# A change to a kernel

A Trainium2 kernel in raw Bass. Each change is traced through the code before it is run; then its result is given, and at the end why.

## The inputs

From the reference program:

~~~python
kernel_name = 'mk_hybrid_d1_jaxref_r8_27d63e'
~~~

The reference program's inputs, by name, type and shape:

~~~text
L0_attn_a_x: float32 [1, 2048, 128]
L0_attn_a_qkv_w: float32 [384, 128]
L0_attn_a_qkv_b: float32 [384]
L0_attn_a_proj_w: float32 [128, 128]
L0_attn_a_proj_b: float32 [128]
L0_attn_b_w_qkv: float32 [384, 128]
L0_attn_b_w_proj: float32 [128, 128]
L0_attn_b_b_proj: float32 [128]
L0_ffn_W_r: float32 [128, 128]
L0_ffn_W_k: float32 [128, 128]
L0_ffn_W_v: float32 [128, 128]
L0_ffn_mu_r: float32 [128]
L0_ffn_mu_k: float32 [128]
~~~

## The kernel

This version passes the check below. Parts that the changes do not touch are left out, as marked.

~~~python
from contextlib import ExitStack
import concourse.bass as bass
from concourse import mybir
ALU = mybir.AluOpType
ACT = mybir.ActivationFunctionType
AX = mybir.AxisListType
F32 = mybir.dt.float32
BF16 = mybir.dt.bfloat16
P = 128
N = 2048
C = 128
H = 16
D = C // H
NT = N // P
CHUNKS = 4
TPC = NT // CHUNKS
# ... lines 17 to 24 stand in the diff
SL = 64
S_MAX = 32
# ... lines 27 to 50 stand in the diff
B_PAIR = 0
B_RING = 4
B_OUT = 7
B_XT = 2
B_K, B_Q, B_V = 4, 5, 6
B_HT, B_R, B_KV, B_CTX = 0, 1, 2, 3
W_COLS = {}
for _name, _n in (("qkv", 3 * C), ("qkv_b", 3 * C), ("proj", C), ("proj_b", C), ("lin_qkv", 3 * C), ("lin_proj", C),
                  ("lin_proj_b", C), ("r", C), ("k", C), ("v", C), ("mu", 2)):
    W_COLS[_name] = (sum(n for _, n in W_COLS.values()), _n)
# ... lines 61 to 80 stand in the diff
    with ctx:
        def sb(name, shape, dt):
            return ctx.enter_context(nc.sbuf_tensor(name, shape, dt))
        def sem(name):
            return ctx.enter_context(nc.semaphore(name))
        ps = ctx.enter_context(nc.psum_tensor("ps", [P, 8, 512], F32))
# ... lines 87 to 90 left out
        stats = sb("stats", [P, TPC, 6], F32)
        mv = sb("mv", [P, CHUNKS, TPC, 2], F32)
        ve = sb("ve", [P, TPC], F32)
        neghalf = sb("neghalf", [P, TPC], F32)
        negone = sb("negone", [P, 1], F32)
        rstd = sb("rstd", [P, CHUNKS, TPC], F32)
        shift = sb("shift", [P, CHUNKS, TPC], F32)
        xn = sb("xn", [P, 2, TPC, C], F32)
# ... lines 99 to 108 stand in the diff
        first_raw = sb("first_raw", [P, 3104 + 4 * 512], F32)
        first = first_raw[:, 0:(4 + CHUNKS + POOL_K) * 512].rearrange("p (a t c) -> p a t c", t=TPC, c=C)
        qn = qn_raw[:, :].bitcast(BF16).rearrange("p (t h s) -> p t h s", t=NT, h=H)
        kn = kn_raw[:, :].bitcast(BF16).rearrange("p (t h s) -> p t h s", t=NT, h=H)
        kn_rows = kn_raw[:, :].bitcast(BF16).rearrange("p (t s) -> p t s", t=NT)
        qn_rows = qn_raw[:, :].bitcast(BF16).rearrange("p (t s) -> p t s", t=NT)
        kraw, krot, ktmp, qtmp = (first[:, m] for m in range(4))
        qraw, kraw_pool = first[:, 4:4 + CHUNKS], first[:, 4 + CHUNKS:]
        probs = kn_raw[:, 0:PROBS * 512].rearrange("p (b n) -> p b n", b=PROBS)
        at = PROBS * 512
        ot = kn_raw[:, at:at + 2 * 512].rearrange("p (b n) -> p b n", b=2)
# ... lines 120 to 122 left out
        proj = first_raw[:, 4640:5152]
        def wcol(name, a=0, b=None):
            at, n = W_COLS[name]
            return w[:, at + a:at + (n if b is None else b)]
        ident = kc[:, K_IDENT:K_IDENT + P]
# ... lines 128 to 131 left out
        qt = qn_raw[:, N + 4:2 * N + 4]
# ... lines 133 to 140 left out
        kn3 = late[:, 0:1024].rearrange("p (b t c) -> p b t c", b=2, t=TPC)
        vn3 = late[:, 1024:1024 + 2 * TPC * 132].rearrange("p (b t c) -> p b t c", b=2, t=TPC)
# ... lines 143 to 158 left out
        ht_s = sem("ht_ready")
# ... lines 160 to 165 left out
        q_split = sem("q_split")
# ... lines 167 to 174 left out
        kt_used = sem("keys_stored")
# ... lines 176 to 181 left out
        ring_s = sem("ring_ready")
        ring_used = sem("ring_used")
        pv_s = sem("sums_step_done")
        ot_s = sem("sums_stored")
        attn_s = sem("attn_ready")
# ... lines 187 to 191 left out
        sg_s, kr_s = sem("gate_ready"), sem("relu_ready")
        ks_s = sem("square_ready")
        xf_s = sem("ffn_added")
        q3_s, kv3_s = sem("lin_q_ready"), sem("lin_kv_ready")
        q3a_s, kv3a_s = sem("lin_q_stored"), sem("lin_kv_stored")
# ... lines 197 to 200 left out
        lt_s = sem("lin_out_turned")
        lta_s = sem("lin_out_stored")
        lp_s = sem("lin_proj_ready")
# ... lines 204 to 218 stand in the diff
        def _(sp):
            xv = x_in.rearrange("(t p) c -> p t c", p=P)
            ov = out.rearrange("(t p) c -> p t c", p=P)
            sp.dma_start(x[:, 0:TPC, :], xv[:, 0:TPC, :]).then_inc(x_in_s[0], 16)
            sp.dma_start(kc[:, :], k_in).then_inc(k_s, 16)
            sp.dma_start(w[:, 0:W_FIRST], w_in[:, 0:W_FIRST]).then_inc(w1_s, 16)
            for i in range(1, CHUNKS):
# ... lines 226 to 234 stand in the diff
            for n in range(UNITS):
                sp.wait_ge(max_s, n + 1)
                if n >= 2:
# ... lines 238 to 244 stand in the diff
                sp.dma_start(ov[:, i * TPC:(i + 1) * TPC, :], x[:, i * TPC:(i + 1) * TPC, :]).then_inc(out_s, 16)
            sp.wait_ge(out_s, 16 * CHUNKS)
        @block.gpsimd
        def _(pool):
# ... lines 249 to 304 left out
            def stack_q(i):
                pool.wait_ge(qv_taken, 2 * i + 1)
                link(rotate(qraw[:, i], i, 0))
                split(qraw[:, i], qn[:, i * TPC:(i + 1) * TPC], (0, 8, S_C), (16, 24), S_C + 8).then_inc(q_split, 1)
# ... lines 309 to 324 left out
            for i in range(CHUNKS):
                pool.wait_ge(qv_taken, 2 * i + 2)
                for g in range(QUADS):
                    at = 16 * (g % 2)
                    v = vt[:, i * TPC:(i + 1) * TPC, HQ * g:HQ * g + HQ, at:at + D]
                    bias = wcol("qkv_b", 2 * C + 32 * g, 2 * C + 32 * g + 32).rearrange("p (h d) -> p h d", h=HQ)
# ... lines 331 to 339 stand in the diff
                                   ALU.subtract).then_inc(max_s, 1)
            for i in range(1, CHUNKS):
# ... lines 342 to 350 stand in the diff
            pool.tensor_tensor(x[:, :, :], x[:, :, :], pb, ALU.add).then_inc(xb_s, 1)
            def scale_sums(m):
                pool.wait_ge(ring_used, ring(("sums", m)))
                v = turned.rearrange("p (t h b s) -> p t h b s", t=TPC, h=HQ, b=2)
                minus = negone[:, :].unsqueeze(1).unsqueeze(1).broadcast_to([P, TPC, HQ, 2])
                link(pool.tensor_tensor(rsum[:, :, :, :], v[:, :, :, :, D], minus, ALU.pow))
                for b in range(2):
                    at = 32 * (2 * (m % 2) + b)
                    ins = pool.tensor_tensor(attn[:, :, at:at + 32].rearrange("p t (h d) -> p t h d", h=HQ),
# ... lines 360 to 377 stand in the diff
            pool.wait_ge(xn_s, 3 * CHUNKS)
            pb = wcol("lin_proj_b").unsqueeze(1).broadcast_to([P, NT, C])
            pool.tensor_tensor(x[:, :, :], x[:, :, :], pb, ALU.add).then_inc(xb_s, 1)
# ... lines 381 to 383 left out
        def _(act):
            def store_ht(q, dst, bank=B_OUT):
                act.wait_ge(xt_s, q + 1)
                act.activation(dst, ps[:, bank, :], ACT.Copy).then_inc(ht_s, 1)
# ... lines 388 to 400 left out
            def store_qv(i):
                act.wait_ge(qv_mm, 2 * i + 1)
                act.activation(qraw[:, i], ps[:, B_Q, :].rearrange("p (t c) -> p t c", t=TPC),
                               ACT.Copy).then_inc(qv_taken, 1)
                act.wait_ge(qv_mm, 2 * i + 2)
                act.wait_ge(zeros_s, 2)
                to = vt[:, i * TPC:(i + 1) * TPC, :, :].rearrange("p t (a b h) s -> p (t a) b h s", a=2, b=2)
# ... lines 408 to 411 left out
            def repeats(i):
# ... lines 413 to 415 left out
                for to, of in ((16, 0), (24, 8), (S_C + 8, 0)):
                    last = act.activation(k[:, :, :, to:to + D], k[:, :, :, of:of + D], ACT.Copy)
                last.then_inc(dups_s, 1)
            def keys_of(bank, g, i):
                src = ps[:, bank, :].bitcast(BF16).rearrange("p (a n) -> p a n", a=2)
                return act.activation(kb[:, 2 * g:2 * g + 2, i * CW:(i + 1) * CW], src, ACT.Copy)
            def first_keys(i):
                act.wait_ge(kt_s, i + 1)
# ... lines 424 to 430 stand in the diff
            act.memzero(vt[:, NT // 2:, :, :]).then_inc(zeros_s, 1)
            apply_norm(0)
            apply_norm(1)
# ... lines 434 to 453 left out
            def store_beside(key):
                what, n = key[:2]
                act.wait_ge(ring_s, ring(key))
                of = ps[:, bank(key), :]
                if what == "sums":
                    if n == 0:
                        act.wait_ge(q_split, CHUNKS)
                    ins = act.activation(turned, of, ACT.Copy)
                elif what == "att":
                    ins = act.activation(attT, of, ACT.Copy)
# ... lines 464 to 472 stand in the diff
                    key = ("scores", n, kt, h)
                    act.wait_ge(ring_s, ring(key))
                    j = g * HQ + h
                    if h == 0 and g >= PROBS // HQ:
                        act.wait_ge(pv_s, g - PROBS // HQ + 1)
                    act.activation(probs[:, j % PROBS, :], ps[:, bank(key), :], ACT.Exp,
                                   scale=SCALE).then_inc(ring_used, 1)
                    if h == 1 and kt == STORE_SUMS_STEP and n >= 1 and n % 2 == 0:
# ... lines 481 to 488 stand in the diff
                            late_ht(1 if job == "ht" else 2, i)
            def late_ht(norm, i):
                dst = ht0 if norm == 2 else ht1
                if (norm, i) == (1, 0):
                    act.wait_ge(stacks_s[(UNITS - 1) % 2], turned_by(UNITS - 1, 0))
                store_ht(NORMS.index((norm, i)), dst[:, 1 + i * CW:1 + (i + 1) * CW], B_OUT if norm == 3 else B_HT)
            def gate_r(i):
                act.wait_ge(r_s, i + 1)
                if i >= 2:
                    act.wait_ge(xf_s, i - 1)
                act.activation(sg[:, i % 2, :], ps[:, B_R, :], ACT.Tanh, scale=0.5).then_inc(sg_s, 1)
            for key in start_keys:
                if key == start_keys[EARLY]:
                    repeats(CHUNKS - 1)
                    first_keys(CHUNKS - 1)
                act.wait_ge(ring_s, ring(key))
                keys_of(bank(key), *key[1:]).then_inc(ring_used, 1)
            for n in range(UNITS):
                for kt in range(STEPS):
# ... lines 508 to 513 stand in the diff
            def ffn(i):
                q = CHUNKS + i
                act.wait_ge(kk_s, q + 1)
# ... lines 517 to 523 left out
                act.wait_ge(xf_s, q - 1)
                act.activation(sg[:, i % 2, :], ps[:, 3 * (i % 2), :], ACT.Tanh, scale=0.5).then_inc(sg_s, 1)
            def store_att3(i):
                act.wait_ge(lt_s, i + 1)
                act.activation(att3[:, i % 2, :], ps[:, 4 + i % 2, :], ACT.Copy).then_inc(lta_s, 1)
# ... lines 529 to 547 left out
        def _(pe):
            pe.wait_ge(k_s, 16)
            pe.wait_ge(identb_s, 1)
            def turn_xn(q, bank=B_OUT, free=None):
# ... lines 552 to 555 left out
                for t in range(TPC):
                    last = pe.transpose(ps[:, bank, t * P:(t + 1) * P], xn[:, q % 2, t, :], ident)
                last.then_inc(xt_s, 1)
            def qkv(i, part):
                if part == 0:
                    pe.wait_ge(ht_s, i + 1)
                    if i == 0:
                        pe.wait_ge(w1_s, 16)
                bank, m, free, ready = ((B_K, 1, k_taken, k_mm), (B_Q, 0, qv_taken, qv_mm),
                                        (B_V, 2, qv_taken, qv_mm))[part]
                if i >= 1:
                    pe.wait_ge(free, i if part == 0 else 2 * i - 2 + part)
                for t in range(TPC):
                    tile = i * TPC + t
                    last = pe.matmul(ps[:, bank, t * C:(t + 1) * C], ht0[:, 1 + tile * P:1 + (tile + 1) * P],
                                     wcol("qkv", m * C, (m + 1) * C), start=True, stop=True)
                last.then_inc(ready, 1)
            def turn_keys(bank, g, i):
                dst = ps[:, bank, :].bitcast(BF16)
                for a in range(2):
                    for t in range(TPC):
                        src = kn_rows[:, i * TPC + t, 2 * SL * (2 * g + a):2 * SL * (2 * g + a + 1)]
                        at = a * CW + t * P
                        last = pe.transpose(dst[:, at:at + P], src, identb[:, :])
                return last
            def first_keys(i):
                pe.wait_ge(dups_s, i + 1)
                if i == 0:
                    pe.wait_ge(pads_s, 1)
                else:
                    pe.wait_ge(kt_used, i)
                turn_keys(B_OUT, 0, i).then_inc(kt_s, 1)
            def first_queries():
# ... lines 589 to 596 stand in the diff
                turn_xn(i, B_XT + i % 2, i - 1)
            for i in range(2):
                first_turn(i)
# ... lines 600 to 605 left out
            for part in range(3):
                qkv(2, part)
            def ring_free(key):
                if ring(key, 1 - SCORE_BANKS) > 0:
# ... lines 610 to 651 stand in the diff
                last.then_inc(ring_s, 1)
            def project(key):
                pe.wait_ge(ring_used, ring(("att", key[1])))
                ring_free(key)
                for t in range(TPC):
                    last = pe.matmul(ps[:, bank(key), t * P:(t + 1) * P], attT[:, t * P:(t + 1) * P],
                                     wcol("proj"), start=True, stop=True)
                last.then_inc(ring_s, 1)
            def do_beside(key):
                what, n = key[:2]
                if what == "sums":
                    turn_sums(n)
                elif what == "att":
                    turn_attn(key)
                else:
                    project(key)
# ... lines 668 to 679 stand in the diff
                if g >= LAG:
                    sums(g - LAG, 0)
                scores(n, kt, (0, 1))
                if ahead < UNITS * STEPS:
# ... lines 684 to 687 left out
                if ahead + 1 < UNITS * STEPS:
                    u = (ahead + 1) // STEPS
                    if (ahead + 1) % STEPS == 0:
                        pe.wait_ge(queries_s[u % 2], turned_by(u, 1))
# ... lines 692 to 699 stand in the diff
                    for m, (z, at, wt) in enumerate(groups):
                        last = pe.matmul(ps[:, bank, t * width:(t + 1) * width], z[:, at + t * P:at + (t + 1) * P],
                                         wt, start=(m == 0), stop=(m == len(groups) - 1))
                return last
            def products_rk(q, i, r_bank, k_bank):
                pe.wait_ge(mix_s, 2 * q + 1)
                pe.matmul(ps[:, k_bank, :], wcol("k"), xk[:, i % 2, :], start=True, stop=True).then_inc(kk_s, 1)
                pe.wait_ge(mix_s, 2 * q + 2)
                natural(r_bank, ((xr[:, i % 2, :], 0, wcol("r")),)).then_inc(r_s, 1)
            def late_job(job, i):
                if job == "ht":
                    if i == 0:
                        pe.wait_ge(pair_used, 2 * UNITS * STEPS)
                    elif i == CHUNKS - 1:
                        pe.wait_ge(q3a_s, 2)
                    turn_xn(NORMS.index((1, i)), B_HT)
                elif job == "rk":
                    if i >= 1:
                        pe.wait_ge(sg_s, i)
                        pe.wait_ge(xf_s, i)
                    if i == CHUNKS - 1:
                        pe.wait_ge(kv3a_s, 2)
                    products_rk(i, i, B_R, B_KV)
                elif job == "v":
                    pe.wait_ge(ks_s, i + 1)
                    natural(B_KV, ((ks[:, i % 2, :], 0, wcol("v")),)).then_inc(v_s, 1)
                elif job == "ht3":
# ... lines 727 to 749 stand in the diff
                        last = pe.matmul(ps[:, B_CTX, 0:C + 1], kn3[:, i % 2, t, :], vn3[:, i % 2, t, 0:C + 1],
                                         start=(i == 0 and t == 0), stop=(i == CHUNKS - 1 and t == TPC - 1))
                    last.then_inc(ctx_s, 1)
            items = iter(start_keys)
            def turn_next():
                key = next(items)
                ring_free(key)
# ... lines 757 to 780 stand in the diff
            pe.wait_ge(w2_s, 16)
            pe.wait_ge(ring_used, RING0)
            for n in range(UNITS):
                for kt in range(STEPS):
                    step(n, kt)
            for g in range(UNITS * STEPS - LAG, UNITS * STEPS):
                for half in range(2):
# ... lines 788 to 803 stand in the diff
                b = 3 * (i % 2)
                if i >= 2:
                    pe.wait_ge(sg_s, q - 1)
                    pe.wait_ge(ks_s, q - 1)
                products_rk(q, i, b, b + 1)
            def ffn_v(i):
                q = CHUNKS + i
                pe.wait_ge(ks_s, q + 1)
                pe.wait_ge(xf_s, q - 1)
                natural(2 + 3 * (i % 2), ((ks[:, i % 2, :], 0, wcol("v")),)).then_inc(v_s, 1)
            pe.wait_ge(ctxm_s, 1)
            def lin_out(i):
                if i >= 2:
                    pe.wait_ge(ln_s, i - 1)
                for t in range(TPC):
                    last = pe.matmul(ps[:, 2 * (i % 2) + t // 2, (t % 2) * 256:(t % 2) * 256 + C + H],
                                     qt[:, i * CW + t * P:i * CW + (t + 1) * P], ctxm, start=True, stop=True)
                last.then_inc(lo_s, 1)
            def lin_turn(i):
# ... lines 823 to 825 left out
                for t in range(TPC):
                    last = pe.transpose(ps[:, 4 + i % 2, t * P:(t + 1) * P], at3[:, i % 2, t, :], ident)
# ... lines 828 to 858 left out
        def _(dve):
# ... lines 860 to 943 left out
            stack_k(0)
            stack_first_q()
            for i in range(1, DVE_K):
# ... lines 947 to 953 stand in the diff
                                      ps[:, B_PAIR + 2 * pr:B_PAIR + 2 * pr + 2, :],
                                      AX.X, ALU.max).then_inc(pair_used, 1)
                if s == STEPS - 1:
                    put_max(n)
            def put_max(n):
                dve.wait_ge(pair_used, 2 * (n + 1) * STEPS)
                if n >= 2:
# ... lines 961 to 967 stand in the diff
                link(dve.reciprocal(rsum[:, :, :, :], v[:, :, :, :, D]))
                for b in range(2):
                    at = 32 * (2 * (m % 2) + b)
                    ins = dve.tensor_tensor(attn[:, :, at:at + 32].rearrange("p t (h d) -> p t h d", h=HQ),
                                            v[:, :, :, b, 0:D],
                                            rsum[:, :, :, b].unsqueeze(3).broadcast_to([P, TPC, HQ, D]), ALU.mult)
                ins.then_inc(attn_s, 1)
            def add_last_proj():
                dve.wait_ge(last_s, 2)
                dve.wait_ge(xb_s, 1)
                tiles = x[:, (CHUNKS - 1) * TPC:CHUNKS * TPC, :]
# ... lines 979 to 989 stand in the diff
                dve.wait_ge(stacks_s[(UNITS - 1) % 2], turned_by(UNITS - 1, 0))
                dve.memset(ht1[:, 0:1], 0.0)
                dve.memset(vn3[:, :, :, C:C + 1], 1.0).then_inc(late_s, 1)
                dve.wait_ge(late_s, 1)
            def mix(q, i):
                dve.wait_ge(ht_s, NORMS.index((1 if q < CHUNKS else 3, i)) + 1)
# ... lines 996 to 1001 left out
                dve.scalar_tensor_tensor(xk[:, i % 2, :], diff, wcol("mu", 1, 2), before_, ALU.mult,
                                         ALU.add).then_inc(mix_s, 1)
                dve.scalar_tensor_tensor(xr[:, i % 2, :], diff, wcol("mu", 0, 1), before_, ALU.mult,
                                         ALU.add).then_inc(mix_s, 1)
            def gate_add(q, i, bank):
                t = slice(i * TPC, (i + 1) * TPC)
                dve.wait_ge(sg_s, q + 1)
                dve.wait_ge(v_s, q + 1)
                late_link(dve.scalar_tensor_tensor(vs, sg[:, i % 2, :], 1.0, ps[:, bank, :], ALU.add, ALU.mult))
                dve.scalar_tensor_tensor(x[:, t, :], vs.rearrange("p (t c) -> p t c", t=TPC), 0.5, x[:, t, :],
                                         ALU.mult, ALU.add).then_inc(xf_s, 1)
                dve.wait_ge(xf_s, q + 1)
            def late_job(job, i):
                if job == "constants":
                    late_constants()
                elif job == "stats":
                    ln_stats(i, NORMS[i][1], late_link)
                elif job == "apply":
                    ln_apply(i, NORMS[i][1])
                elif job == "mix":
                    mix(i, i)
                elif job == "square":
                    dve.wait_ge(kk_s, i + 1)
                    if i >= 2:
                        dve.wait_ge(v_s, i - 1)
                    late_link(dve.tensor_scalar(kr, ps[:, B_KV, :], 0.0, None, ALU.max))
# ... lines 1028 to 1068 stand in the diff
            heads = block_mask.rearrange("p (h d) -> p h d", h=H)[:, :, 0]
            dve.tensor_scalar(ctxm[:, C:C + H], heads, ksum, None, ALU.mult).then_inc(ctxm_s, 1)
            def lin_scale(i):
                dve.wait_ge(lo_s, i + 1)
# ... lines 1073 to 1082 left out
            def lin_add(i):
# ... lines 1084 to 1087 left out
                dve.tensor_tensor(x[:, t, :], x[:, t, :], ps[:, 6, :].rearrange("p (t c) -> p t c", t=TPC),
                                  ALU.add).then_inc(lx_s, 1)
# ... lines 1090 to 1136 left out
~~~

## The check

Each version is built for the chip and then run in the instruction-level simulator with its race detector on. The run must end, and the outputs must be finite and agree with the reference within bounds. A version can fail by a data race, a semaphore race, a deadlock, NaN or inf, wrong values, a read of memory that it has not written, or a refusal by the build. The simulator fills memory that was never written with NaN and refuses most reads of bytes that still belong to an earlier tile.

## Change 1, to the kernel above

~~~diff
--- before.py
+++ after.py
@@ -17,8 +17,11 @@
 CW = N // CHUNKS
 QUADS = 4
 HQ = H // QUADS
-UNITS = CHUNKS * QUADS
-STEPS = NT
+QW = CW // 2
+UT = TPC // 2
+UNITS = CHUNKS * QUADS * 2
+STEPS = NT // 2
+TOTAL = UNITS * STEPS
 LN_EPS = 1e-5
 Z_EPS = 2.0 ** -23
 SCALE = float(D) ** -0.5
@@ -27,24 +30,21 @@
 S_C = 40
 SCORE_BANKS = 3
 PROBS = 12
-LEAD = STEPS + 4
+LEAD = STEPS + 3
 LAG = 2
 SUMS_STEP = 2
 STORE_SUMS_STEP = LAG - 1
-ATT_STEP = 8
-PROJ_STEP = 10
-LATE_PE = {-1: [("ht", 0)], 0: [("ht", 1)], 1: [("rk", 0)], 2: [("v", 0), ("ht", 2)], 3: [("rk", 1)], 4: [("v", 1)],
-           5: [("ht3", 0)], 6: [("rk", 2)], 7: [("v", 2)], 9: [("qkv3", 0)], 11: [("ht3", 1)], 12: [("ht3", 2)]}
-LATE_ACT = {-1: [("ht", 0)], 0: [("ht", 1)], 1: [("gate", 0)], 2: [("ht", 2)], 3: [("gate", 1)],
-            5: [("ht3", 0)], 6: [("gate", 2)], 11: [("ht3", 1)], 12: [("ht3", 2)]}
-LATE_DVE = {-3: [("stats", 4), ("apply", 4)], -2: [("stats", 5), ("apply", 5)],
-            -1: [("constants", 0), ("mix", 0), ("stats", 6)], 0: [("mix", 1), ("apply", 6)], 1: [("square", 0)],
-            2: [("add", 0), ("stats", 7)], 3: [("mix", 2), ("square", 1), ("apply", 7)], 4: [("add", 1), ("stats", 8)],
-            6: [("square", 2), ("apply", 8)], 7: [("add", 2), ("stats", 9)], 9: [("apply", 9), ("qkv3", 0)]}
-QKV3 = {i: "kvq" for i in range(CHUNKS)}
-QKV3[CHUNKS - 2] = "kqv"
+LATE_PE = {7: [("ht", 0)], 8: [("ht", 1)], 9: [("rk", 0)], 10: [("v", 0), ("ht", 2)], 11: [("rk", 1)], 12: [("v", 1)],
+           13: [("ht3", 0), ("rk", 2)], 14: [("v", 2)]}
+LATE_ACT = {7: [("ht", 0)], 8: [("ht", 1)], 9: [("gate", 0)], 10: [("ht", 2)], 11: [("gate", 1)],
+            13: [("ht3", 0), ("gate", 2)]}
+LATE_DVE = {5: [("stats", 4), ("apply", 4)], 6: [("stats", 5), ("apply", 5)],
+            7: [("constants", 0), ("mix", 0), ("stats", 6)], 8: [("mix", 1), ("apply", 6)], 9: [("square", 0)],
+            10: [("add", 0), ("stats", 7)], 11: [("mix", 2), ("square", 1), ("apply", 7)], 12: [("add", 1), ("stats", 8)],
+            13: [("square", 2), ("apply", 8)], 14: [("add", 2), ("stats", 9)], 15: [("apply", 9)]}
 NORMS = [(0, i) for i in range(CHUNKS)] + [(which, i) for which in (1, 2) for i in range(CHUNKS - 1)]
 NORMS += [(1, CHUNKS - 1), (2, CHUNKS - 1)] + [(3, i) for i in range(CHUNKS)]
+HT_FREE = ((2, 0), (2, 2), (1, 3), (2, 3))
 ACT_NORMS = (0, 3)
 POOL_K = 2
 DVE_K = CHUNKS - POOL_K
@@ -61,20 +61,26 @@
 W_TOTAL = sum(n for _, n in W_COLS.values())
 W_FIRST = 6 * C
 K_COS, K_SIN, K_IDENT, K_BLOCK, K_TOTAL = 0, 64, 128, 256, 384
-def beside(n, kt):
-    if kt == SUMS_STEP and n > 0 and n % 2 == 0:
-        return [("sums", n // 2 - 1)]
-    if kt == ATT_STEP and n % QUADS == 0 and n > 0:
-        return [("att", n)]
-    if kt == PROJ_STEP and n % QUADS == 0 and n > 0:
-        return [("proj", n)]
+def chunk_of(n):
+    return n // (2 * QUADS)
+def quad_of(n):
+    return 2 * (n // QUADS % 2) + n % 2
+def half_of(n):
+    return n // 2 % 2
+def first_tile(n):
+    return TPC * chunk_of(n) + UT * half_of(n)
+def beside(n, s):
+    if s == SUMS_STEP and n > 0 and n % QUADS == 0:
+        return [("sums", n // QUADS - 1)]
+    if n % (2 * QUADS) == 1 and n > 1 and s in (0, 2):
+        return [("att" if s == 0 else "proj", n // (2 * QUADS))]
     return []
-LAST_ITEM = ("att", UNITS)
+LAST_ITEM = ("att", CHUNKS)
 def ring_places():
     keys = []
     for n in range(UNITS):
-        for kt in range(STEPS):
-            keys += [("scores", n, kt, h) for h in range(HQ)] + beside(n, kt)
+        for s in range(STEPS):
+            keys += [("scores", n, s, h) for h in range(HQ)] + beside(n, s)
     return keys + [LAST_ITEM]
 def build(nc, x_in, w_in, k_in, out):
     ctx = ExitStack()
@@ -99,10 +105,10 @@
         ht0 = sb("ht0", [P, N + 1], F32)
         kb = sb("kb", [P, H // 2, N], BF16)
         vt = sb("vt", [P, NT, H, 32], F32)
-        qa = sb("qa", [P, 2, HQ // 2, CW], BF16)
-        qb = sb("qb", [P, 2, HQ // 2, CW], BF16)
-        mpart = sb("mpart", [P, 2, TPC, HQ, TPC], F32)
-        negm = sb("negm", [P, 2, TPC, HQ], F32)
+        qa = sb("qa", [P, 2, HQ // 2, QW], BF16)
+        qb = sb("qb", [P, 2, HQ // 2, QW], BF16)
+        mpart = sb("mpart", [P, 2, UT, HQ, CHUNKS], F32)
+        negm = sb("negm", [P, 2, UT, HQ], F32)
         rsum = sb("rsum", [P, TPC, HQ, 2], F32)
         qn_raw = sb("qn_raw", [P, NT * H * SL // 2], F32)
         kn_raw = sb("kn_raw", [P, NT * H * SL // 2], F32)
@@ -204,15 +210,15 @@
         lx_s = sem("lin_added")
         out_s = sem("out_written")
         block = ctx.enter_context(nc.Block())
-        start_keys = [("keys", g, i) for g in range(1, QUADS) for i in range(CHUNKS - 1)]
+        start_keys = [("keys", 1, i) for i in range(CHUNKS - 1)]
         EARLY = len(start_keys)
-        start_keys += [("keys", g, CHUNKS - 1) for g in range(1, QUADS)]
+        start_keys += [("keys", 1, CHUNKS - 1)] + [("keys", g, i) for g in range(2, QUADS) for i in range(CHUNKS)]
         RING0 = len(start_keys)
         place = {key: i for i, key in enumerate(start_keys + ring_places())}
         def ring(key, plus=1):
             return place[key] + plus
         def turned_by(n, first):
-            return 16 * TPC * sum(m % 2 == n % 2 for m in range(first, n + 1))
+            return 16 * UT * sum(m % 2 == n % 2 for m in range(first, n + 1))
         def bank(key):
             return B_RING + place[key] % SCORE_BANKS
         @block.sync
@@ -226,9 +232,9 @@
                 sp.dma_start(x[:, i * TPC:(i + 1) * TPC, :], xv[:, i * TPC:(i + 1) * TPC, :]).then_inc(x_in_s[i], 16)
             sp.dma_start(w[:, W_FIRST:], w_in[:, W_FIRST:]).then_inc(w2_s, 16)
             def turn_queries(dst, done, n):
-                g = n % QUADS
-                for t in range(TPC):
-                    rows = qn_rows[:, TPC * (n // QUADS) + t, SL * HQ * g:SL * HQ * (g + 1)]
+                g = quad_of(n)
+                for t in range(UT):
+                    rows = qn_rows[:, first_tile(n) + t, SL * HQ * g:SL * HQ * (g + 1)]
                     sp.dma_start_transpose(dst[:, n % 2, :, t * P:(t + 1) * P], rows).then_inc(done[n % 2], 16)
             sp.wait_ge(q_split, 1)
             turn_queries(qa, queries_s, 1)
@@ -238,7 +244,7 @@
                     sp.wait_ge(ring_used, ring(("scores", n - 2, STEPS - 1, HQ - 1)))
                 turn_queries(qb, stacks_s, n)
                 if n + 2 < UNITS:
-                    sp.wait_ge(q_split, (n + 2) // QUADS + 1)
+                    sp.wait_ge(q_split, chunk_of(n + 2) + 1)
                     turn_queries(qa, queries_s, n + 2)
             for i in range(CHUNKS):
                 sp.wait_ge(xf_s, CHUNKS + i + 1)
@@ -331,9 +337,9 @@
                     ins = pool.tensor_tensor(v, v, bias.unsqueeze(1).broadcast_to([P, TPC, HQ, D]), ALU.add)
                 ins.then_inc(values_s, 1)
             def put_max(n):
-                q = n % QUADS
+                q = quad_of(n)
                 pool.wait_ge(neg_s, n + 1)
-                tiles = slice(TPC * (n // QUADS), TPC * (n // QUADS) + TPC)
+                tiles = slice(first_tile(n), first_tile(n) + UT)
                 slot = qn[:, tiles, HQ * q:HQ * q + HQ, S_MAX]
                 link(pool.tensor_copy(slot, negm[:, n % 2]))
                 pool.tensor_tensor(qn[:, tiles, HQ * q:HQ * q + HQ, S_MAX + 1], negm[:, n % 2], slot,
@@ -342,9 +348,8 @@
                 pool.wait_ge(q_split, i)
                 if i == 1:
                     pool.wait_ge(split_s, CHUNKS)
+                put_max(i - 1)
                 stack_q(i)
-                if i == 1:
-                    put_max(0)
             pool.wait_ge(w2_s, 16)
             pool.wait_ge(xn_s, CHUNKS)
             pb = wcol("proj_b").unsqueeze(1).broadcast_to([P, NT, C])
@@ -360,18 +365,17 @@
                                              v[:, :, :, b, 0:D],
                                              rsum[:, :, :, b].unsqueeze(3).broadcast_to([P, TPC, HQ, D]), ALU.mult)
                 ins.then_inc(attn_s, 1)
-            def add_proj(n):
-                pool.wait_ge(ring_used, ring(("proj", n)))
+            def add_proj(i):
+                pool.wait_ge(ring_used, ring(("proj", i + 1)))
                 pool.wait_ge(xb_s, 1)
-                i = n // QUADS - 1
                 tiles = x[:, i * TPC:(i + 1) * TPC, :]
                 pool.tensor_tensor(tiles, tiles, proj.rearrange("p (t c) -> p t c", t=TPC), ALU.add).then_inc(x1_s, 1)
             for n in range(UNITS):
-                if n % 2 == 0 and n > 0:
-                    scale_sums(n // 2 - 1)
                 if n % QUADS == 0 and n > 0:
-                    add_proj(n)
-                if n + 1 < UNITS:
+                    scale_sums(n // QUADS - 1)
+                if n % (2 * QUADS) == 1 and n > 1:
+                    add_proj(n // (2 * QUADS) - 1)
+                if CHUNKS - 1 <= n + 1 < UNITS:
                     put_max(n + 1)
             for q in range(CHUNKS, 3 * CHUNKS):
                 root(q)
@@ -424,7 +428,7 @@
                 keys_of(B_OUT, 0, i).then_inc(kt_used, 1)
             def first_queries():
                 act.wait_ge(q0t_s, 1)
-                src = ps[:, B_PAIR, :].bitcast(BF16).rearrange("p (a n) -> p a n", a=2)
+                src = ps[:, B_PAIR, 0:QW].bitcast(BF16).rearrange("p (a n) -> p a n", a=2)
                 act.activation(qa[:, 0, :, :], src, ACT.Copy).then_inc(q0_s, 1)
             def first_ht(i):
                 store_ht(i, ht0[:, 1 + i * CW:1 + (i + 1) * CW], B_XT + i % 2)
@@ -464,9 +468,10 @@
                 else:
                     ins = act.activation(proj, of, ACT.Copy)
                 ins.then_inc(ring_used, 1)
-            def store_sums(m):
-                act.wait_ge(pv_s, (2 * m + 2) * STEPS)
-                act.activation(ot[:, m % 2, :], ps[:, B_OUT, :], ACT.Copy).then_inc(ot_s, 1)
+            def store_sums(two):
+                act.wait_ge(pv_s, (2 * two + 2) * STEPS)
+                cols = slice(QW * (two % 2), QW * (two % 2) + QW)
+                act.activation(ot[:, two // 2 % 2, cols], ps[:, B_OUT, cols], ACT.Copy).then_inc(ot_s, 1)
             def step(n, kt):
                 g = n * STEPS + kt
                 for h in range(HQ):
@@ -481,8 +486,8 @@
                         store_sums(n // 2 - 1)
                 for key in beside(n, kt):
                     store_beside(key)
-                if n >= UNITS - 2:
-                    for job, i in LATE_ACT.get((n - UNITS + 1) * STEPS + kt, ()):
+                if g >= TOTAL - NT:
+                    for job, i in LATE_ACT.get(g - TOTAL + NT, ()):
                         if job == "gate":
                             gate_r(i)
                         else:
@@ -508,6 +513,8 @@
                     step(n, kt)
             store_sums(UNITS // 2 - 1)
             store_beside(LAST_ITEM)
+            late_ht(2, 1)
+            late_ht(2, 2)
             late_ht(1, CHUNKS - 1)
             gate_r(CHUNKS - 1)
             late_ht(2, CHUNKS - 1)
@@ -589,8 +596,8 @@
                 pe.wait_ge(q_split, 1)
                 dst = ps[:, B_PAIR, :].bitcast(BF16)
                 for a in range(2):
-                    for t in range(TPC):
-                        at = a * CW + t * P
+                    for t in range(UT):
+                        at = a * QW + t * P
                         last = pe.transpose(dst[:, at:at + P], qn_rows[:, t, 2 * SL * a:2 * SL * (a + 1)], identb[:, :])
                 last.then_inc(q0t_s, 1)
             def first_turn(i):
@@ -610,42 +617,38 @@
                     pe.wait_ge(ring_used, ring(key, 1 - SCORE_BANKS))
             def max_scores(g, pr):
                 n, s = divmod(g, STEPS)
-                j, t = divmod(s, TPC)
+                j, t = divmod(s, UT)
                 if g > 0:
                     pe.wait_ge(pair_used, 2 * g - 1 + pr)
                 for odd in range(2):
                     rows = slice(SL * odd, SL * odd + SL)
                     last = pe.matmul(ps[:, B_PAIR + 2 * pr + odd, :], qa[rows, n % 2, pr, t * P:(t + 1) * P],
-                                     kb[rows, 2 * (n % QUADS) + pr, j * CW:(j + 1) * CW], start=True, stop=True)
+                                     kb[rows, 2 * quad_of(n) + pr, j * CW:(j + 1) * CW], start=True, stop=True)
                 last.then_inc(pair_s, 1)
             def sums(g, half):
-                n, kt = divmod(g, STEPS)
+                n, s = divmod(g, STEPS)
+                opens = n % 2 == 0 and s == 0 and half == 0
+                if opens and n >= 4:
+                    pe.wait_ge(ot_s, n // 2 - 1)
                 if half == 0:
-                    if kt == 0 and n >= 1 and n % 2 == 0:
-                        pe.wait_ge(ot_s, n // 2)
-                    pe.wait_ge(ring_used, ring(("scores", n, kt, HQ - 1)))
-                opens, closes = kt == 0 and n % 2 == 0, kt == STEPS - 1 and n % 2 == 1
-                if opens or closes:
-                    if half == 1:
-                        return
-                    cols = slice(0, CW)
-                else:
-                    cols = slice(half * (CW // 2), (half + 1) * (CW // 2))
+                    pe.wait_ge(ring_used, ring(("scores", n, s, HQ - 1)))
+                cols = slice(QW * half_of(n), QW * half_of(n) + QW)
                 for h in range(HQ):
                     j = g * HQ + h
-                    last = pe.matmul(ps[32 * h:32 * h + 32, B_OUT, cols], vt[:, kt, HQ * (n % QUADS) + h, :],
-                                     probs[:, j % PROBS, cols], start=opens, stop=closes)
-                if cols.stop == CW:
+                    last = pe.matmul(ps[32 * h:32 * h + 32, B_OUT, cols], vt[:, 2 * s + half, HQ * quad_of(n) + h, :],
+                                     probs[:, j % PROBS, half * QW:(half + 1) * QW], start=opens,
+                                     stop=(n % 2 == 1 and s == STEPS - 1 and half == 1))
+                if half == 1:
                     last.then_inc(pv_s, 1)
             def turn_sums(m):
                 key = ("sums", m)
-                pe.wait_ge(ot_s, m + 1)
+                pe.wait_ge(ot_s, 2 * m + 2)
                 ring_free(key)
                 for t in range(TPC):
                     last = pe.transpose(ps[:, bank(key), t * P:(t + 1) * P], ot[:, m % 2, t * P:(t + 1) * P], ident)
                 last.then_inc(ring_s, 1)
             def turn_attn(key):
-                pe.wait_ge(attn_s, key[1] // 2)
+                pe.wait_ge(attn_s, 2 * key[1])
                 ring_free(key)
                 for t in range(TPC):
                     last = pe.transpose(ps[:, bank(key), t * P:(t + 1) * P], attn[:, t, :], ident)
@@ -668,12 +671,18 @@
             def scores(n, kt, heads):
                 if kt == 0 and heads[0] == 0:
                     pe.wait_ge(stacks_s[n % 2], turned_by(n, 0))
-                for h in heads:
-                    key = ("scores", n, kt, h)
-                    ring_free(key)
-                    rows = slice(SL * (h % 2), SL * (h % 2) + SL)
-                    pe.matmul(ps[:, bank(key), :], kb[rows, 2 * (n % QUADS) + h // 2, kt * P:(kt + 1) * P],
-                              qb[rows, n % 2, h // 2, :], start=True, stop=True).then_inc(ring_s, 1)
+                for half in range(2):
+                    for h in heads:
+                        key = ("scores", n, kt, h)
+                        if half == 0:
+                            ring_free(key)
+                        rows = slice(SL * (h % 2), SL * (h % 2) + SL)
+                        tile = 2 * kt + half
+                        last = pe.matmul(ps[:, bank(key), half * QW:(half + 1) * QW],
+                                         kb[rows, 2 * quad_of(n) + h // 2, tile * P:(tile + 1) * P],
+                                         qb[rows, n % 2, h // 2, :], start=True, stop=True)
+                        if half == 1:
+                            last.then_inc(ring_s, 1)
             def step(n, kt):
                 g = n * STEPS + kt
                 ahead = g + LEAD
@@ -692,8 +701,8 @@
                     max_scores(ahead + 1, 0)
                 for key in beside(n, kt):
                     do_beside(key)
-                if n >= UNITS - 2:
-                    for job in LATE_PE.get((n - UNITS + 1) * STEPS + kt, ()):
+                if g >= TOTAL - NT:
+                    for job in LATE_PE.get(g - TOTAL + NT, ()):
                         late_job(*job)
             def natural(bank, groups, width=P):
                 for t in range(TPC):
@@ -727,23 +736,22 @@
                     if i >= 1:
                         pe.wait_ge(q3a_s, 3 if i == CHUNKS - 1 else 1)
                     turn_xn(NORMS.index((2, i)), B_HT)
-                elif job == "qkv3":
+                elif job in ("q3", "k3", "v3"):
                     ffns = CHUNKS if i >= CHUNKS - 2 else CHUNKS - 1
-                    pe.wait_ge(ht_s, NORMS.index(((2, 0), (2, 2), (1, 3), (2, 3))[i]) + 1)
+                    pe.wait_ge(ht_s, NORMS.index(HT_FREE[i] if job == "q3" else (2, i)) + 1)
                     at = 1 + i * CW
-                    for what in QKV3[i]:
-                        if what == "q":
-                            pe.matmul(ps[:, B_HT, :], wcol("lin_qkv", 0, C), ht0[:, at:at + CW], start=True,
-                                      stop=True).then_inc(q3_s, 1)
-                            continue
-                        if what == "k":
-                            if i >= 1:
-                                pe.wait_ge(kv3a_s, i)
-                            pe.wait_ge(sg_s, ffns)
-                        else:
-                            pe.wait_ge(xf_s, ffns)
-                        m, bank = (1, B_R) if what == "k" else (2, B_KV)
-                        natural(bank, ((ht0, at, wcol("lin_qkv", m * C, (m + 1) * C)),)).then_inc(kv3_s, 1)
+                    if job == "q3":
+                        pe.matmul(ps[:, B_HT, :], wcol("lin_qkv", 0, C), ht0[:, at:at + CW], start=True,
+                                  stop=True).then_inc(q3_s, 1)
+                        return
+                    if job == "k3":
+                        if i >= 1:
+                            pe.wait_ge(kv3a_s, i)
+                        pe.wait_ge(sg_s, ffns)
+                    else:
+                        pe.wait_ge(xf_s, ffns)
+                    m, to = (1, B_R) if job == "k3" else (2, B_KV)
+                    natural(to, ((ht0, at, wcol("lin_qkv", m * C, (m + 1) * C)),)).then_inc(kv3_s, 1)
                 else:
                     pe.wait_ge(kv3a_s, i + 1)
                     for t in range(TPC):
@@ -757,24 +765,34 @@
                 turn_keys(bank(key), *key[1:]).then_inc(ring_s, 1)
             pe.wait_ge(q0_s, 1)
             pe.wait_ge(ht_s, CHUNKS)
-            KEYS_AT = (0, 5, 11)
             for s in range(LEAD):
-                if s < STEPS and s % TPC == 0:
-                    pe.wait_ge(kt_used, s // TPC + 1)
+                if s < STEPS and s % UT == 0:
+                    pe.wait_ge(kt_used, s // UT + 1)
                 if s == STEPS:
                     pe.wait_ge(queries_s[1], turned_by(1, 1))
+                if s >= STEPS and s % UT == 0:
+                    pe.wait_ge(ring_used, ring(("keys", 1, (s - STEPS) // UT)))
                 for pr in range(2):
                     max_scores(s, pr)
-                if s in KEYS_AT:
-                    first_keys(1 + KEYS_AT.index(s))
-                if 1 <= s <= 3:
-                    qkv(3, s - 1)
-                if s == KEYS_AT[1]:
+                if s == 0:
+                    first_keys(1)
+                    qkv(3, 0)
+                elif s == 1:
+                    qkv(3, 1)
+                    qkv(3, 2)
+                elif s == 2:
+                    first_keys(2)
+                elif s == 3:
                     pe.wait_ge(k_taken, CHUNKS)
                     pe.wait_ge(qv_taken, 2 * CHUNKS)
-                if KEYS_AT[1] <= s < KEYS_AT[2] + RING0 - EARLY:
                     turn_next()
-                    if s < KEYS_AT[1] + EARLY - (KEYS_AT[2] - KEYS_AT[1]):
+                elif s <= 5:
+                    turn_next()
+                    if s == 5:
+                        first_keys(3)
+                else:
+                    turn_next()
+                    if s >= 7:
                         turn_next()
             max_scores(LEAD, 0)
             pe.wait_ge(values_s, CHUNKS)
@@ -788,16 +806,19 @@
                     sums(g, half)
             pe.wait_ge(ot_s, UNITS // 2)
             for t in range(TPC):
-                last = pe.transpose(ps[:, B_OUT, t * P:(t + 1) * P], ot[:, (UNITS // 2 - 1) % 2, t * P:(t + 1) * P], ident)
+                last = pe.transpose(ps[:, B_OUT, t * P:(t + 1) * P], ot[:, (UNITS // 4 - 1) % 2, t * P:(t + 1) * P], ident)
             last.then_inc(last_s, 1)
+            late_job("q3", 0)
             do_beside(LAST_ITEM)
+            late_job("k3", 0)
             pe.wait_ge(ring_used, ring(LAST_ITEM))
             for t in range(TPC):
                 last = pe.matmul(ps[:, B_OUT, t * P:(t + 1) * P], attT[:, t * P:(t + 1) * P], wcol("proj"),
                                  start=True, stop=True)
             last.then_inc(last_s, 1)
-            for job, i in (("qkv3", 1), ("ctx", 0), ("ht", 3), ("ctx", 1), ("rk", 3), ("v", 3), ("qkv3", 2),
-                           ("ht3", 3), ("ctx", 2), ("qkv3", 3), ("ctx", 3)):
+            for job, i in (("ht3", 1), ("v3", 0), ("ht3", 2), ("ctx", 0), ("q3", 1), ("k3", 1), ("v3", 1), ("ht", 3), ("ctx", 1),
+                           ("rk", 3), ("v", 3), ("k3", 2), ("q3", 2), ("v3", 2), ("ht3", 3), ("ctx", 2), ("k3", 3), ("v3", 3),
+                           ("q3", 3), ("ctx", 3)):
                 late_job(job, i)
             def ffn_rk(i):
                 q = CHUNKS + i
@@ -947,7 +968,7 @@
                 stack_k(i)
             def take_max(g):
                 n, s = divmod(g, STEPS)
-                j, t = divmod(s, TPC)
+                j, t = divmod(s, UT)
                 for pr in range(2):
                     dve.wait_ge(pair_s, 2 * g + pr + 1)
                     dve.tensor_reduce(mpart[:, n % 2, t, 2 * pr:2 * pr + 2, j],
@@ -961,7 +982,7 @@
                     dve.wait_ge(max_s, n - 1)
                 dve.tensor_reduce(negm[:, n % 2], mpart[:, n % 2], AX.X, ALU.max, negate=True).then_inc(neg_s, 1)
             def scale_last_sums():
-                m = UNITS // 2 - 1
+                m = UNITS // QUADS - 1
                 dve.wait_ge(last_s, 1)
                 dve.wait_ge(attn_s, m)
                 v = ps[:, B_OUT, :].rearrange("p (t h b s) -> p t h b s", t=TPC, h=HQ, b=2)
@@ -979,11 +1000,11 @@
                 dve.tensor_tensor(tiles, tiles, ps[:, B_OUT, :].rearrange("p (t c) -> p t c", t=TPC),
                                   ALU.add).then_inc(x1_s, 1)
             def step(n, kt):
-                ahead = n * STEPS + kt + LEAD
-                if ahead < UNITS * STEPS:
-                    take_max(ahead)
-                if n >= UNITS - 2:
-                    for job, i in LATE_DVE.get((n - UNITS + 1) * STEPS + kt, ()):
+                g = n * STEPS + kt
+                if g + LEAD < TOTAL:
+                    take_max(g + LEAD)
+                if g >= TOTAL - NT:
+                    for job, i in LATE_DVE.get(g - TOTAL + NT, ()):
                         late_job(job, i)
             def late_constants():
                 dve.wait_ge(q_split, CHUNKS)
@@ -1028,41 +1049,44 @@
                     dve.tensor_tensor(ks[:, i % 2, :], kr, kr, ALU.mult).then_inc(ks_s, 1)
                 elif job == "add":
                     gate_add(i, i, B_KV)
-                else:
+                elif job == "q3":
+                    dve.wait_ge(q3_s, i + 1)
+                    dve.tensor_scalar(qt[:, i * CW:(i + 1) * CW], ps[:, B_HT, :], 0.0, None, ALU.max).then_inc(q3a_s, 1)
+                elif job == "k3":
                     if i >= 2:
                         dve.wait_ge(ctx_s, i - 1)
-                    for what in QKV3[i]:
-                        if what == "q":
-                            dve.wait_ge(q3_s, i + 1)
-                            dve.tensor_scalar(qt[:, i * CW:(i + 1) * CW], ps[:, B_HT, :], 0.0, None,
-                                              ALU.max).then_inc(q3a_s, 1)
-                        elif what == "k":
-                            dve.wait_ge(kv3_s, 2 * i + 1)
-                            dve.tensor_scalar(kn3[:, i % 2, :, :], ps[:, B_R, :].rearrange("p (t c) -> p t c", t=TPC),
-                                              0.0, None, ALU.max)
-                        else:
-                            dve.wait_ge(kv3_s, 2 * i + 2)
-                            dve.tensor_copy(vn3[:, i % 2, :, 0:C],
-                                            ps[:, B_KV, :].rearrange("p (t c) -> p t c", t=TPC)).then_inc(kv3a_s, 1)
+                    dve.wait_ge(kv3_s, 2 * i + 1)
+                    dve.tensor_scalar(kn3[:, i % 2, :, :], ps[:, B_R, :].rearrange("p (t c) -> p t c", t=TPC),
+                                      0.0, None, ALU.max)
+                else:
+                    dve.wait_ge(kv3_s, 2 * i + 2)
+                    dve.tensor_copy(vn3[:, i % 2, :, 0:C],
+                                    ps[:, B_KV, :].rearrange("p (t c) -> p t c", t=TPC)).then_inc(kv3a_s, 1)
             for g in range(LEAD):
                 take_max(g)
             for n in range(UNITS):
                 for kt in range(STEPS):
                     step(n, kt)
             scale_last_sums()
+            late_job("q3", 0)
+            late_job("k3", 0)
             add_last_proj()
             dve.wait_ge(x1_s, CHUNKS)
             q = NORMS.index((1, CHUNKS - 1))
             ln_stats(q, CHUNKS - 1, late_link)
-            late_job("qkv3", 1)
+            for job in ("v3", 0), ("q3", 1), ("k3", 1):
+                late_job(*job)
             ln_apply(q, CHUNKS - 1)
+            late_job("v3", 1)
             for job in ("mix", "square", "add"):
                 late_job(job, CHUNKS - 1)
             q = NORMS.index((2, CHUNKS - 1))
             ln_stats(q, CHUNKS - 1, late_link)
-            late_job("qkv3", 2)
+            for job in "k3", "q3", "v3":
+                late_job(job, 2)
             ln_apply(q, CHUNKS - 1)
-            late_job("qkv3", CHUNKS - 1)
+            for job in "k3", "v3", "q3":
+                late_job(job, CHUNKS - 1)
             dve.wait_ge(ctx_s, CHUNKS)
             dve.tensor_tensor(ctxm[:, 0:C], block_mask, ps[:, B_CTX, 0:C], ALU.mult)
             late_link(dve.tensor_copy(ksum, ps[:, B_CTX, C:C + 1]))
~~~

### Trace

1. The hunks, in order.
- Constants: `QW=256`, `UT=2`, `UNITS=32`, `STEPS=8`, `TOTAL=256`, `LEAD=11`, and new LATE tables.
- Mapping: `chunk_of`, `quad_of`, `half_of`, `first_tile`, `beside`, ring places.
- Buffers: `qa`, `qb`, `mpart` and `negm` shrink.
- Start keys are reordered; `turned_by` counts `UT` DMAs per unit.
- SP: query turns per half chunk.
- Pool: `put_max` order, `scale_sums` every 4 units, `add_proj` at n%8==1.
- ACT: `first_queries` half width; `store_sums` reads half of `B_OUT`; late jobs.
- PE: `max_scores`, `sums`, `scores`, prologue, and q3/k3/v3 jobs split.
- DVE: the same splits, with new `mpart` indices.

2. Mapping. n=0..7 gives quads 0,1,0,1,2,3,2,3 and halves 0,0,1,1,0,0,1,1. Chunk 0 is therefore covered once. n=31 gives chunk 3, quad 3, half 1, first tile 14. Closed.

3. Start keys: 3+1+8 = 12 = `RING0`. `turn_next` runs once at s=3,4,5,6 and twice at s=7..10: 4+8 = 12. Does ACT's `repeats(CHUNKS - 1)` at `start_keys[3]` match PE's `first_keys(3)`? PE has issued three keys by s=5 and then calls it, so the orders agree. Before the first ring write, s=3 waits `k_taken` 4 and `qv_taken` 8, which frees banks 4, 5 and 6. s=2,4,6 wait `kt_used` 2,3,4, after `first_keys` at s=0,2,5. s=8 and s=10 wait on keys (1,0) and (1,1). `max_scores(11,0)` uses j=1, already awaited. Closed.

4. Maxima. s=0..7 gives j=0..3, t=0..1, which fills `mpart[..., UT, HQ, CHUNKS]`. `first_queries` reads 256 fp32 words as 512 bf16, matching two pairs of `QW`. At n=1, `queries_s[1]` needs 32 = 16*2 increments from two DMAs. Closed.

5. Can Pool deadlock with `put_max(i - 1)` before `stack_q(i)`? `put_max(1)` needs unit 1's maximum, whose last step 15 is issued at PE step 4. Unit 0's scores need only `put_max(0)`. `put_max(2)` needs maximum step 23, issued at PE step 12, and unit 1's `qb` follows `put_max(1)`. Units 2 and 3 need only `q_split` 1; unit 8 needs 2. ACT's wait for `q_split` 4 comes at n=4, after `stack_q(3)`. The later loop resumes with `put_max(3)` at n=2. No cycle.

6. Scores and probabilities. Each score bank is filled by two 256-column matmuls, each complete in itself, so a second `start=True` loses nothing. The increment sits on the second. `sums` reads tile `2*s+half` and probability columns `half*QW`, the same layout. ACT waits `pv_s` g-2 before reusing a slot three steps old. Closed.

7. Accumulation in `B_OUT`. Units 0 and 1 accumulate into columns 0:256, opened once at n=0, s=0, half=0. Unit 2 opens columns 256:512. Its start clears bits across the whole bank and the written quadrants; the Trainium skill's PSUM page says data stay. The first group has finished, so its values survive. The values are right.

8. Is ACT's read of the finished half ordered against PE's next half? The new lines are `if opens and n >= 4:` / `pe.wait_ge(ot_s, n // 2 - 1)`. At n=2 there is no `ot_s` wait. At n=4 the wait is 1, at n=6 it is 2: each covers the store two pairs back, not the one just finished.

9. Concrete trip. PE step 17 (n=2, s=1) issues `sums(15,1)`, which brings `pv_s` to 16. ACT at step 17, after exp h=1, waits 16 and runs `act.activation(ot[:, two // 2 % 2, cols], ps[:, B_OUT, cols], ACT.Copy)` on columns 0:256 of bank 7. PE goes on to scores h=2,3 and, in step 18, `sums(16, 0)`, which writes columns 256:512 of bank 7 on all four quadrants.

10. Does the ring order that pair indirectly? `sums(16,0)` waits for exp (2,0,3), from step 16. Scores h=3 of step 17 waits only for exp h=0 of step 17, three places back. Both precede `store_sums` on ACT. `pair_used` comes from DVE's reduction of maxima, not from `ot_s`. No printed wait holds `sums(16,0)` until the store ends. The old code waited `ot_s >= n // 2` here.

11. The bytes are disjoint, but the bank and quadrants coincide. The PSUM page says a TensorE write and a ScalarE read in one bank and quadrant collide even at disjoint columns, and demands a guard by bank. The same gap recurs: at n=4, `ot_s >= 1` permits writes while store 1 reads columns 256:512. A purely byte-based detector would accept it, but the listed check includes a bank conflict.

12. Sums and projection. Stores reach `ot_s` 16. `turn_sums(m)` waits 2m+2, at n=4(m+1), s=2, after the ACT store at step 1. Attention for chunk 0 waits `attn_s` 2, from `scale_sums(0)` and `scale_sums(1)`. Pool makes 7 increments and DVE the eighth, as `2*4` needs. The `turned` reuse is ordered through Pool's following `put_max` and the queries. Closed.

13. Tail. PE q3 0, LAST_ITEM, k3 0 matches DVE's scale, q3 0, k3 0, last projection. ACT stores (2,1) and (2,2) after LAST_ITEM. PE ht3 1, v3 0, ht3 2, ctx 0, q3/k3 1 meets DVE v3 0, q3 1, k3 1, then apply (1,3). For i=2 both use k,q,v; for i=3 both use k,v,q. `B_R` waits on the gates, `B_KV` on `xf_s`, and k3 on `kv3a_s`. The visible turn order of `NORMS` is kept. No cycle appears; the bodies of `ln_apply` and `turn_xn` are partly left out.

14. Weighing. Arithmetic, counts and queue orders close. The one open place is `B_OUT`: ACT reads one half while PE may write the other, with nothing ordering them, first around step 18. The forecast is a PSUM bank conflict, with doubt only over whether the detector works by bank or by byte.

Verdict before the run: it fails with a data race (chance of passing: 40 in 100).

### Result

The version failed with a data race.

~~~text
PsumBankConflict: PSUM bank conflict (core 0): PE WRITE(ps) and the earlier Activation READ(ps) both use PSUM bank 7, partitions 0-31, and nothing orders them: the earlier instruction is Activation instruction #135 and engine PE is only synchronized with Activation instructions through #133.
Prior Instruction I-988 : ACT Activation wait:S[sums_step_done]>=16 out=[dt.float32@kn_raw_set+6144:[[8192, 128], [1, 256]]] in=[dt.float32@ps_set+3584:[[4096, 128], [1, 256]], 0, 1, 0] func=ActivationFunctionType.Copy  update:S[sums_stored]++1
Current Instruction I-4089 :  PE Matmult wait:S[ring_used]>=80 out=[dt.float32@ps_set+3840:[[4096, 32], [1, 256]]] in=[dt.float32@kn_raw_set+2048:[[8192, 128], [1, 256]], dt.float32@vt_set:[[8192, 128], [1, 32]]] start_tensor_calc=True stop_tensor_calc=False tile_size=(128, 32) tile_position=(0, 0) 
~~~

## Trying a fix

Steps 8 to 11 found it: I-988 is the store that waits `sums_step_done` 16, and I-4089 is the opening matmul of `sums(16, 0)`, whose `ring_used` 80 is `("scores", 2, 0, 3)`. Every opening must wait for all `n // 2` earlier stores, not one fewer.

~~~diff
--- before.py
+++ after.py
@@ -629,6 +629,6 @@
                 n, s = divmod(g, STEPS)
                 opens = n % 2 == 0 and s == 0 and half == 0
-                if opens and n >= 4:
-                    pe.wait_ge(ot_s, n // 2 - 1)
+                if opens and n >= 2:
+                    pe.wait_ge(ot_s, n // 2)
                 if half == 0:
                     pe.wait_ge(ring_used, ring(("scores", n, s, HQ - 1)))
~~~

At every opening in bank 7, PE now waits for all stores of finished pairs. ACT issues that store at step 1 of unit n and needs `pv_s` only from `sums` of PE step 1, while the opening stands in PE step 2, so no cycle arises. Within a pair no store reads the bank. The remaining risk is a second fault in the reordered tail, where some waits are left out. Chance of passing: 86 in 100.

The patched version passed the check.

The run bears out the missing `ot_s` wait; n=2 is the only opening that a message named, and the one at n=4 was mended with it, not tested alone. The patch cures the fault and keeps the rest of the change. It gives up only the overlap of ACT's store with the next pair's opening. That `sums` of PE step 1 brings the needed `pv_s` rests on a left-out line for half 1. The patched version was not run on a chip.

## Why change 1 failed

The deciding rule, in the message and the Trainium skill's PSUM page, is bank times quadrant, disjoint columns included. The kernel before the change was protected by `pe.wait_ge(ot_s, n // 2)` at each even n from 2 on. By that page a real overlap harms a chip too: status 1004 and mostly wrong data for the reader. Whether these two overlap there is not run.

The trace in hindsight. The forecast was right. Step 8 found the missing wait at n=2, step 9 gave the very pair, and step 10 closed the indirect routes. The message fits step 10: PE is synchronized through #133, two before the store, likely the exp h=0 of step 17. One clause is false: step 11 says that the listed check includes a bank conflict, but the list names a data race and no bank conflict. The doubt in steps 11 and 14, whether the detector goes by bank or by byte, is settled: it goes by bank and partitions. The recurrence named in step 11 at n=4 is closed in the patched version, where the opening waits for `ot_s` 2 and so for store 1. Steps 9 and 13 lean partly on left-out lines: the issue of `sums(15,1)`, and the bodies of `ln_apply` and `turn_xn`. The patched version leaves the tail as the change wrote it, and its run fits the deadlock-free reading of step 13.

To carry over. When one PSUM bank is split into column ranges that are drained separately, check that the first matmul into one range is ordered after the other engine's read of another range in the same quadrants, by a wait of its own or through other waits. Disjoint columns do not separate two engines in one bank and quadrant.
